# A change to a kernel

A Trainium2 kernel in raw Bass. Each change is traced through the code before it is run; then its result is given, and at the end why.

## The inputs

From the reference program:

~~~python
kernel_name = 'mk_recurrent_d2_jaxref_r8_e3ce61'
~~~

The reference program's inputs, by name, type and shape:

~~~text
L0_attn_x: float32 [16, 256, 128]
L0_attn_phazor: float32 [128, 2]
L0_attn_phazor_init: float32 [128, 2]
L0_attn_last_conv_re: float32 [128]
L0_attn_last_conv_im: float32 [128]
L0_ffn_router_w: float32 [128, 32]
L0_ffn_w_gate: float32 [32, 128, 96]
L0_ffn_w_up: float32 [32, 128, 96]
L0_ffn_w_down: float32 [32, 96, 128]
L0_ffn_sh_gate: float32 [128, 256]
L0_ffn_sh_up: float32 [128, 256]
L0_ffn_sh_down: float32 [256, 128]
L0_ffn_sh_gate_w: float32 [128, 1]
L1_attn_wq: float32 [128, 128]
L1_attn_bq: float32 [128]
L1_attn_wk: float32 [128, 128]
L1_attn_bk: float32 [128]
L1_attn_wv: float32 [128, 128]
L1_attn_bv: float32 [128]
L1_ffn_w_gate: float32 [8, 128]
L1_ffn_w_fc: float32 [8, 64, 128]
L1_ffn_w_proj: float32 [8, 128, 64]
~~~

## The kernel

This version passes the check below. Parts that the changes do not touch are left out, as marked.

~~~python
from contextlib import ExitStack
import concourse.bass as bass
from concourse import mybir
ALU = mybir.AluOpType
ACT = mybir.ActivationFunctionType
AX = mybir.AxisListType
F32 = mybir.dt.float32
BF16 = mybir.dt.bfloat16
I32 = mybir.dt.int32
U32 = mybir.dt.uint32
P = 128
SEQ = 256
NSEQ = 16
NT = NSEQ * SEQ // P
# ... lines 15 to 20 stand in the diff
CH1 = E1 * I1 // P
NH = 2
HT = NT // NH
ST = -(-(HT * P * TOP0 + E0 * (P - 1)) // P // GT) * GT
SG = ST // GT
FSEQ = NSEQ // 2
# ... lines 27 to 30 left out
EPS = 1e-5
SCALE = float(P) ** -0.5
class Chain:
    def __init__(self, eng, sem):
        self.eng, self.sem, self.n, self.base = eng, sem, 0, 0
    def mark(self, ins):
        self.n += 1
        ins.then_inc(self.sem, 1)
        return self.base + self.n
    def after(self, mark):
        self.eng.wait_ge(self.sem, mark)
    def link(self, ins):
        self.after(self.mark(ins))
    def link_beside(self, step, count):
        done = [0]
        def link(ins):
            m = self.mark(ins)
            if done[0] < count:
                step(done[0])
                done[0] += 1
            self.after(m)
# ... lines 52 to 62 stand in the diff
    for k, (first, count) in enumerate(BATCHES[1:], 1):
        if turned(b - 2) == first + count - 1:
            return k
    return None
# ... lines 67 to 70 left out
def rsqrt_steps(nc, link, y, v, h):
    w = y.shape[-1]
    yi, vi, half, t = y.bitcast(I32), v.bitcast(I32), h[:, 0:w], h[:, w:2 * w]
    link(nc.vector.tensor_scalar(yi, vi, 1, None, ALU.logical_shift_right))
    nc.vector.tensor_scalar(half, v, -0.5, None, ALU.mult)
    link(nc.vector.tensor_scalar(yi, yi, -1.0, float(0x5F3759DF), ALU.mult, ALU.add))
    for _ in range(3):
        link(nc.vector.tensor_tensor(t, y, y, ALU.mult))
        link(nc.vector.tensor_tensor(t, t, half, ALU.mult))
# ... lines 80 to 86 stand in the diff
    x_rows = x.rearrange("b (t p) d -> p (b t) d", p=P)
    out_rows = out.rearrange("b (t p) d -> b p t d", p=P)
    ctx = ExitStack()
    with ctx:
        def sb(name, shape, dt=F32):
            return ctx.enter_context(nc.sbuf_tensor(name, shape, dt))
# ... lines 93 to 107 stand in the diff
        shg = sb("shg", [P, ISH])
        shu = sb("shu", [P, ISH])
        shd = sb("shd", [P, ISH // P, P])
        sh_gate_t = sb("sh_gate_t", [P, NT])
        raw1 = sb("raw1", [P, 3, P])
        raw_fc = sb("raw_fc", [P, CH1, P])
# ... lines 114 to 116 left out
        fcT = sb("fcT", [P, CH1, P])
        prT = sb("prT", [P, CH1, P])
# ... lines 119 to 124 left out
        zeros = sb("zeros", [P, 2048])
# ... lines 126 to 144 left out
        top8_i = sb("top8_i", [P, HT, 8], U32)
        top_f = sb("top_f", [P, HT * TOP0])
        tw = sb("tw", [P, HT, TOP0])
        tsum = sb("tsum", [P, HT])
        onehot = sb("onehot", [P, HT * TOP0, E0])
        picked = sb("picked", [P, HT * TOP0, E0], BF16)
        route_tmp = sb("route_tmp", [P, 4, HT * E0])
        tot_em = route_tmp[:, 0, :].rearrange("p (e t) -> p e t", e=E0)
        cum_em = route_tmp[:, 1, :].rearrange("p (e t) -> p e t", e=E0)
        pos = route_tmp[:, 2, :].rearrange("p (t e) -> p t e", t=HT)
        not_first = route_tmp[:, 3, :].rearrange("p (e t) -> p e t", e=E0)
        cnt_i = sb("cnt_i", [P, E0], I32)
        tiles_e = sb("tiles_e", [P, E0])
        tile_end = sb("tile_end", [P, E0])
        tile_cmp = sb("tile_cmp", [P, E0])
        tile_ex = sb("tile_ex", [P, 1])
        slot_i = sb("slot_i", [P, HT * TOP0], I32)
        slot_a = sb("slot_a", [P, HT * TOP0], I32)
# ... lines 163 to 186 stand in the diff
        r1 = sb("r1", [P, 4])
        t1 = sb("t1", [P, 8])
        qk_sb = hs_h[0]
        v_sb = decay_t1[:].rearrange("p (a d) -> p a d", a=2)
        lg1 = sb("lg1", [P, NT, E1])
        g8, g8_i = top8[:, 0:BT, :], top8_i[:, 0:BT, :]
# ... lines 193 to 211 left out
        ps = ctx.enter_context(nc.psum_tensor("ps", [P, 8, 512], F32))
        def bank(n, width=512):
            return ps[:, n, 0:width]
# ... lines 215 to 219 left out
        zero_set = sem("zero_set")
        filled = [sem(f"filled{r}") for r in range(NH)]
# ... lines 222 to 237 left out
        ex_ready = sem("ex_ready")
        exT_row = sem("exT_row")
        routed = sem("routed")
        slots_ready = sem("slots_ready")
        sent = [sem(f"sent{r}") for r in range(NH)]
# ... lines 243 to 250 left out
        sh_done = sem("sh_done")
# ... lines 252 to 254 left out
        rows_in = [sem(f"rows_in{u}") for u in range(4)]
# ... lines 256 to 259 left out
        e_act = sem("e_act")
        e_aT = sem("e_aT")
        e_aTs = sem("e_aTs")
# ... lines 263 to 271 stand in the diff
        c_xn_kept = sem("c_xn_kept")
        c_lg = sem("c_lg")
        c_lgs = sem("c_lgs")
# ... lines 275 to 299 left out
        N_FILL = 6
        RANKS_AFTER, IDS_AFTER = 2, 4
        N = NH * SG
        def half_starts(n):
            return n % SG == 0
        def half_ends(n):
            return n % SG == SG - 1
# ... lines 307 to 314 left out
        def _(sp):
            for t, (a, b, src) in enumerate(((0, 2, phazor), (2, 4, phazor_init),
                                             (4, 5, last_re.rearrange("(d a) -> d a", a=1)),
                                             (5, 6, last_im.rearrange("(d a) -> d a", a=1)))):
                sp.dma_start(phz[:, a:b], src).then_inc(phz_in, 16)
# ... lines 320 to 322 left out
            sp.dma_start(rw[:, 0:E0], router_w).then_inc(rw_in, 16)
            sp.dma_start(rw[:, E0:E0 + 1], sh_gate_w).then_inc(rw_in, 16)
            n = 0
            for dst, src in (
# ... lines 327 to 336 left out
                (raw_fc[:], w_fc.rearrange("(c e) i h -> (e i) c h", c=CH1)),
                (raw_pr[:], w_proj.rearrange("e h i -> h e i")),
            ):
                sp.dma_start(dst, src).then_inc(w_in, 16)
                n += 1
            assert n == N_W
            sp.wait_ge(pool_c, 7)
            for k in (1, 2):
                sp.dma_start(expert_sel[k * E1:(k + 1) * E1, :, :], expert_sel[0:E1, :, :]).then_inc(sel_in, 16)
            sp.wait_ge(zero_set, 1)
# ... lines 347 to 354 stand in the diff
                    sp.dma_start(w_dn[:].rearrange("i (e h) -> i e h", e=E0),
                                 w_down.rearrange("e i h -> i e h")).then_inc(we_in, 16)
            def store(r, it, slot):
                sp.wait_ge(e_out, r * SG + it + 1)
                sp.dma_start(expert_groups[r][bass.ds(it, 1), :, :].rearrange("a p n -> (a p) n"),
                             eo[slot]).then_inc(e_stored[slot], 16)
# ... lines 361 to 367 stand in the diff
                    for s in range(4):
                        store(r - 1, SG - 4 + s, s)
                sp.wait_ge(sent[r], 16 * HT * TOP0)
                for s in range(4):
                    load(r, s, s)
                with sp.Fori(1, SG // 4) as i:
                    for s in range(4):
                        load(r, i * 4 + s, s)
                        store(r, (i - 1) * 4 + s, s)
            def load_xn(b, u):
                if isinstance(b, int) and b < 2:
# ... lines 379 to 385 stand in the diff
                             fin[u]).then_inc(stored[u], 16)
            load_xn(0, 0)
            load_xn(1, 1)
            for s in range(4):
                store(NH - 1, SG - 4 + s, s)
            with sp.Fori(0, NSEQ // 2 - 1) as i:
# ... lines 392 to 394 left out
            for u in range(2):
                store_out(NSEQ - 2 + u, u)
            for s in range(2):
                sp.wait_ge(stored[s], 16 * NSEQ // 2)
        @block.gpsimd
        def _(pool):
            chain = Chain(pool, pool_link)
# ... lines 402 to 415 left out
            g.tensor_copy(ident_bf[:], ident[:]).then_inc(pool_c, 1)
# ... lines 417 to 419 left out
            g.affine_select(out=expert_sel[0:E1], in_=expert_sel[0:E1], compare_op=ALU.is_ge, fill=0.0,
                            base=I1 - 1, pattern=[[-P, CH1], [-1, P]], channel_multiplier=I1).then_inc(pool_c, 1)
# ... lines 422 to 446 left out
            chain.link(scaled(tab_tmp[:], trig[:, 1, 1:SEQ + 1], phz[:, 5:6]))
            chain.link(g.tensor_tensor(past[:], past[:], tab_tmp[:], ALU.subtract))
            pool.wait_ge(exp_ready, 2)
            g.tensor_tensor(past[:], past[:], decay_t1[:], ALU.mult)
            chain.link(scaled(decay[:], decay[:], cs[:, 4:5]))
            g.memset(decay[:, :, 0:1], 0.0).then_inc(tables, 1)
            for r in range(NH):
                pool.wait_ge(filled[r], 16 * N_FILL)
                for t in range(HT):
                    if t in (0, GT):
                        pool.wait_ge(slots_ready, r * 2 + 1 + t // GT)
                    for k in range(TOP0):
# ... lines 459 to 477 stand in the diff
            pe.wait_ge(rw_in, 32)
            def logits_of(it):
                pe.wait_ge(xT_sb, it + 1)
                if it >= 2:
                    pe.wait_ge(lg_sb, it - 1)
                for j in range(GT):
                    mm = pe.matmul(ps[:, 2 + it % 2, j * (E0 + 1):(j + 1) * (E0 + 1)],
                                   xnT[:, (it * GT + j) * P:(it * GT + j + 1) * P], rw[:], start=True, stop=True)
                mm.then_inc(lg_ps, 1)
            def ranks(r):
                pe.wait_ge(pool_c, 7)
                w = GT * E0
                for g in range(HT // GT):
                    pe.wait_ge(picked_ready, r * HT // GT + g + 1)
                    of = picked[:, g * GT * TOP0:(g + 1) * GT * TOP0, :].rearrange("p (t k) e -> p t k e", k=TOP0)
                    for to, rows_before in ((6, not_before), (7, ones_bf)):
                        for k in range(TOP0):
                            mm = pe.matmul(ps[:, to, g * w:(g + 1) * w], rows_before[:], of[:, :, k, :],
                                           start=(k == 0), stop=(k == TOP0 - 1))
# ... lines 497 to 503 stand in the diff
                    if it >= 2:
                        pe.wait_ge(xT_sb, it - 1)
                    for j in range(GT):
                        mm = pe.transpose(ps[:, it % 2, j * P:(j + 1) * P], xn_tok[:, it * GT + j, :], ident[:])
                    mm.then_inc(xT_ps, 1)
                    if it % (NG // NH):
                        logits_of(it - 1)
                logits_of((r + 1) * NG // NH - 1)
# ... lines 512 to 514 left out
            pe.wait_ge(lg_sb, NG // NH)
            for j in range(3):
                last = pe.transpose(ps[:, 2, j * P:(j + 1) * P], raw1[:, j, :], ident[:])
            last.then_inc(wT_ps, 1)
            for j in range(CH1):
                last = pe.transpose(ps[:, 3, j * P:(j + 1) * P], raw_fc[:, j, :], ident[:])
            last.then_inc(wT_ps, 1)
            for j in range(CH1):
                last = pe.transpose(ps[:, 4, j * P:(j + 1) * P],
                                    raw_pr[:].rearrange("h e i -> h (e i)")[:, j * P:(j + 1) * P], ident[:])
            last.then_inc(wT_ps, 1)
            pe.transpose(ps[:, 5, 0:E1], raw_g1[:], ident[0:E1, 0:E1])
            pe.matmul(ps[:, 5, P:2 * P], ones[0:1, :], bv_r[:], start=True, stop=True).then_inc(wT_ps, 1)
# ... lines 528 to 540 left out
            def shared_out(it, u):
                pe.wait_ge(sh_hid, it + 1)
                if not (isinstance(it, int) and it < 2):
                    pe.wait_ge(sh_done, it - 1)
# ... lines 545 to 577 left out
            pe.wait_ge(sh_done, NSEQ)
            pe.wait_ge(we_in, 48)
            pe.wait_ge(routed, NH)
            for b in range(EARLY, PRE):
                turn_s(b)
            def ids(at):
                _, v = nc.values_load_multi_w_load_instructions(
                    tile_expert[0:1, bass.ds(at, GT)], engines=[mybir.EngineType.PE], min_val=0, max_val=E0 - 1,
                    skip_runtime_bounds_check_because="VectorE clamps the ids to E0 - 1")
                return v
            def rows_T(n, slot, fills, first=False):
                pe.wait_ge(rows_in[slot], fills * 16)
# ... lines 590 to 596 stand in the diff
                if not first:
                    pe.wait_ge(e_aTs, n)
                for j in range(GT):
                    mm = pe.transpose(ps[0:I0, 5, j * P:(j + 1) * P], act[u][:, j, :], ident[:])
                mm.then_inc(e_aT, 1)
            def down(n, u, e, first=False):
                pe.wait_ge(e_aTs, n + 1)
                if not first:
                    pe.wait_ge(e_out, n)
                for j in range(GT):
                    mm = pe.matmul(ps[:, 6, j * P:(j + 1) * P], actT[u][:, j * P:(j + 1) * P],
                                   w_dn[:, bass.ds(e[j] * P, P)], start=True, stop=True)
                mm.then_inc(e_dn, 1)
# ... lines 610 to 624 left out
            def gate_logits(p):
                pe.wait_ge(c_xn_kept, p + 1)
# ... lines 627 to 654 left out
            for n in range(N):
                q, step = norm_step(n)
# ... lines 657 to 666 left out
            pe.wait_ge(e_out, N)
            pe.wait_ge(c_lgs, FSEQ // 2 - 1)
# ... lines 669 to 685 left out
            for b in range(NSEQ):
                u = b % 2
                pe.wait_ge(xr_in[u], 16 * (b // 2 + 1))
# ... lines 689 to 743 left out
        def _(sc):
            a = nc.scalar
            chain = Chain(sc, act_link)
            sc.wait_ge(mag_ready, 1)
            sc.wait_ge(pool_c, 7)
            a.activation(cs[:, 4:5], cs[:, 3:4], ACT.Exp).then_inc(exp_ready, 1)
            a.activation(decay_t1[:], iota_t1[:], ACT.Exp, scale=cs[:, 3:4]).then_inc(exp_ready, 1)
            def copy_logits(it):
                sc.wait_ge(lg_ps, it + 1)
                a.copy(logits[:, it * GT:(it + 1) * GT, :].rearrange("p t e -> p (t e)"),
                       bank(2 + it % 2, GT * (E0 + 1))).then_inc(lg_sb, 1)
            def exp_top(r):
                sc.wait_ge(tw_in, r + 1)
                a.activation(tw[:], tw[:], ACT.Exp).then_inc(tw_exp, 1)
            def copy_half(r):
                for it in range(r * NG // NH, (r + 1) * NG // NH):
                    sc.wait_ge(xT_ps, it + 1)
                    a.copy(xnT[:, it * GW:(it + 1) * GW], bank(it % 2)).then_inc(xT_sb, 1)
# ... lines 762 to 764 left out
                sc.wait_ge(lg_sb, (r + 1) * NG // NH)
# ... lines 766 to 769 left out
            sc.wait_ge(wT_ps, 4)
            a.copy(w1T[:].rearrange("p a b -> p (a b)"), bank(2, 384)).then_inc(wT_sb, 1)
            a.copy(fcT[:].rearrange("p a b -> p (a b)"), bank(3)).then_inc(wT_sb, 1)
            a.copy(prT[:].rearrange("p a b -> p (a b)"), bank(4)).then_inc(wT_sb, 1)
            a.copy(g1T[:], bank(5, E1))
            a.copy(bv_all[:], ps[:, 5, P:2 * P]).then_inc(wT_sb, 1)
            def stage_s(it, u):
                sc.wait_ge(sh_ps, it + 1)
                if it >= 2:
                    sc.wait_ge(sh_hid, it - 1)
                a.activation(hs_t[u][:].rearrange("p a t -> p (a t)"), bank(2 * u), ACT.Silu).then_inc(sh_silu, 1)
            def copy_s(b):
                sc.wait_ge(s_ps, b + 1)
                a.copy(xnT[:, bass.ds(b * SEQ, SEQ)], ps[:, 7, 0:SEQ]).then_inc(s_tok, 1)
# ... lines 784 to 793 left out
            def copy_xT(n, u):
                sc.wait_ge(e_xT, n + 1)
                if not (isinstance(n, int) and n < 2):
                    sc.wait_ge(e_gu, n - 1)
                a.copy(exT[u], bank(0)).then_inc(e_xTs, 1)
            def silu_gate(n, u):
                sc.wait_ge(e_gu, n + 1)
                if not (isinstance(n, int) and n < 2):
                    sc.wait_ge(e_act, n - 1)
                a.activation(sg[u][:].rearrange("p (a b) i -> p a b i", a=2),
                             ps[:, 1 + 2 * u:3 + 2 * u, :].rearrange("p a (b i) -> p a b i", b=2)[:, :, :, 0:I0],
                             ACT.Silu).then_inc(e_sg, 1)
            def copy_out(n, slot, rnd):
# ... lines 807 to 813 stand in the diff
                sc.wait_ge(e_aT, n + 1)
# ... lines 815 to 827 stand in the diff
            def logits_between(p, count):
                sc.wait_ge(c_lg, count)
                copy_gate_logits(p)
            def start_half(n):
                copy_xT(n, n % 2)
                copy_xT(n + 1, (n + 1) % 2)
                silu_gate(n, n % 2)
# ... lines 835 to 848 stand in the diff
            def tanh_gates(k):
                sc.wait_ge(d_gd, k + 1)
                a.activation(gth[:], gd[:], ACT.Tanh, scale=0.5).then_inc(d_gth, 1)
            for n in range(N):
                q, step = norm_step(n)
                turn = after = None
                if turned_s(n) is not None:
                    turn = lambda: copy_s(turned_s(n))
                if q == 0 and step == 0:
                    sc.wait_ge(sent[0], 16 * HT * TOP0)
                if q and step == 1:
                    turn = lambda: copy_xn(q - 1)
                if q and step == 2:
                    turn = lambda: logits_between(q - 1, q)
                if step == 2:
                    after = lambda: silu_f(q)
                if step == 0 and q == FSEQ // 2 - 1:
                    after = lambda: tanh_gates(0)
                if half_starts(n):
                    start_half(n)
# ... lines 869 to 876 stand in the diff
                    sc.wait_ge(d_fin, b)
                a.activation(mth[:], bank(3, SEQ), ACT.Tanh, scale=0.5).then_inc(d_mth, 1)
            for b in range(NSEQ):
                u = b % 2
                sc.wait_ge(d_qk, b + 1)
                if b:
                    sc.wait_ge(d_s, b)
                for j in range(2):
                    last = a.activation(qk_sb[:, j, :], ps[:, 2, j * SEQ:(j + 1) * SEQ], ACT.Identity,
                                        bias=bqk[:, j:j + 1])
                last.then_inc(d_qks, 1)
                sc.wait_ge(d_v, b + 1)
                if b:
                    sc.wait_ge(d_o, b)
                if turned(b - 2) is not None:
                    copy_gate_logits(turned(b - 2))
                a.copy(v_sb, ps[:, 7, 0:SEQ].rearrange("p (a d) -> p a d", a=2)).then_inc(d_vs, 1)
                sc.wait_ge(d_nmx, b + 1)
                for j in range(2):
                    last = a.activation(pr[:, j, :], ps[:, 6, j * SEQ:(j + 1) * SEQ], ACT.Exp,
                                        bias=nmx[:, j:j + 1], scale=SCALE, accum_out=den[:, j:j + 1])
                last.then_inc(d_p, 1)
                batch, place = batch_of(b)
                if place == 0:
                    sc.wait_ge(d_gT, batch + 1)
# ... lines 902 to 904 left out
                sc.wait_ge(d_h, b + 1)
                if b >= 2:
                    sc.wait_ge(d_moe, b - 1)
                a.activation(hg[u], ps[:, 4:6, :].rearrange("p a (b n) -> p (a b) n", b=2),
                             ACT.Gelu).then_inc(d_hg, 1)
                sc.wait_ge(d_pT, b + 1)
                a.copy(pT[:].rearrange("p a b -> p (a b)"), bank(2)).then_inc(d_pTs, 1)
                if b:
                    tanh_moe(b - 1, b == 1)
                if gated(b) is not None:
                    tanh_gates(gated(b))
                if turned(b + 1) is not None:
                    tanh_f(turned(b + 1))
                if turned(b - 1) is not None:
                    copy_xn(turned(b - 1))
            tanh_moe(NSEQ - 1, False)
        @block.vector
        def _(dve):
# ... lines 923 to 929 stand in the diff
                return v.bn_stats(stats[:, t, :], x_tok[:, t, :])
            def norm0(r, beside=None):
                beside = beside or (lambda k: None)
                T0, T1 = r * HT, (r + 1) * HT
                for t in range(max(T0, stats_done), T1):
                    last = row_stats(t)
                    if t % 4 == 3:
                        beside((t - T0) // 4)
                link(last)
                m, va, t = mean[:, T0:T1], var[:, T0:T1], rtmp[:, 0:HT]
                s = stats[:, T0:T1, :]
# ... lines 941 to 948 left out
                for t in range(T0, T1):
                    last = v.tensor_scalar(xn_tok[:, t, :], x_tok[:, t, :], mean[:, t:t + 1], rstd[:, t:t + 1],
                                           ALU.subtract, ALU.mult)
                    if t % GT == GT - 1:
                        last.then_inc(xn_ready, 1)
                        beside(4 + (t - T0) // 4)
            def route(r, beside=None):
                beside = beside or (lambda k: None)
                T0 = r * HT
# ... lines 958 to 960 left out
                for g in range(HT // GT):
                    tiles = slice(g * GT, (g + 1) * GT)
                    dve.wait_ge(lg_sb, r * HT // GT + g + 1)
                    for t in range(g * GT, (g + 1) * GT):
                        last = v.max(top8[:, t, :], logits[:, T0 + t, 0:E0])
                    link(last)
                    for t in range(g * GT, (g + 1) * GT):
                        last = v.max_index(top8_i[:, t, :], top8[:, t, :], logits[:, T0 + t, 0:E0])
                    link(last)
                    if g == HT // GT - 1:
                        v.tensor_tensor(tw[:], top8[:, :, 0:TOP0], top8[:, :, 0:1].to_broadcast([P, HT, TOP0]),
                                        ALU.subtract).then_inc(tw_in, 1)
                    v.tensor_tensor(pk4[:, tiles, :, :], experts, top8_i[:, tiles, 0:TOP0]
                                    .rearrange("p t (k a) -> p t k a", a=1).to_broadcast([P, GT, TOP0, E0]),
                                    ALU.is_equal).then_inc(picked_ready, 1)
                    beside(g)
# ... lines 977 to 983 stand in the diff
                link(v.tensor_tensor_scan(cum_em.rearrange("p e t -> p (e t)"), not_first.rearrange("p e t -> p (e t)"),
                                          tot_em.rearrange("p e t -> p (e t)"), 0.0, ALU.mult, ALU.add))
                beside(4)
                link(v.tensor_scalar(cnt_i[:], cum_em[:, :, HT - 1], float(P - 1), None, ALU.add))
                link(v.tensor_scalar(cnt_i[:], cnt_i[:], 7, None, ALU.logical_shift_right))
                link(v.tensor_copy(tiles_e[:], cnt_i[:]))
                link(v.tensor_tensor_scan(tile_end[:], ones[:, 0:E0], tiles_e[:], 0.0, ALU.mult, ALU.add))
                link(v.tensor_tensor(tiles_e[:], tile_end[:], tiles_e[:], ALU.subtract))
                link(v.tensor_scalar(tiles_e[:], tiles_e[:], float(P), None, ALU.mult))
                link(v.tensor_tensor(cum_em, cum_em,
                                     tiles_e[:].rearrange("p (e a) -> p e a", a=1).to_broadcast([P, E0, HT]), ALU.add))
                link(v.tensor_tensor(pos, bank(6).rearrange("p (t e) -> p t e", t=HT),
                                     cum_em.rearrange("p e t -> p t e"), ALU.add))
                for c, (a, b) in enumerate(((0, GT), (GT, HT))):
                    for k in range(TOP0):
                        last = v.tensor_tensor(oh4[:, a:b, k, :], pk4[:, a:b, k, :], pos[:, a:b, :], ALU.mult)
                    link(last)
                    beside(5 + 2 * c)
                    of = slice(a * TOP0, b * TOP0)
                    link(v.tensor_reduce(top_f[:, of], onehot[:, of, :], AX.X, ALU.add))
                    sl = slot_of[:, (T0 + a) * TOP0:(T0 + b) * TOP0]
# ... lines 1005 to 1007 left out
                    link(v.tensor_tensor(sl, sl, slot_a[:, of], ALU.add))
                    link(v.tensor_scalar(slot_a[:, of], slot_i[:, of], 7, GT - 1, ALU.logical_shift_right, ALU.bitwise_and))
                    v.tensor_tensor(sl, sl, slot_a[:, of], ALU.add).then_inc(slots_ready, 1)
# ... lines 1011 to 1019 stand in the diff
            lk = chain.link_beside(row_stats, stats_done)
            lk(v.tensor_tensor(cs[:, 9:10], phz[:, 1:2], phz[:, 1:2], ALU.mult))
            lk(v.scalar_tensor_tensor(out=cs[:, 0:1], in0=phz[:, 0:1], scalar=phz[:, 0:1], in1=cs[:, 9:10],
                                        op0=ALU.mult, op1=ALU.add))
            rsqrt_steps(nc, lk, cs[:, 13:14], cs[:, 0:1], cs[:, 14:16])
            v.tensor_scalar(cs[:, 1:3], phz[:, 0:2], cs[:, 13:14], None, ALU.mult)
            lk(v.tensor_tensor(cs[:, 3:4], cs[:, 0:1], cs[:, 13:14], ALU.mult))
# ... lines 1027 to 1029 left out
            v.memset(ones[:], 1.0)
# ... lines 1031 to 1034 left out
            def shared_hidden(it):
# ... lines 1036 to 1039 left out
                v.tensor_tensor(hs_h[u][:].rearrange("p a t -> p (a t)"), hs_t[u][:].rearrange("p a t -> p (a t)"),
                                bank(2 * u + 1), ALU.mult).then_inc(sh_hid, 1)
            def shared_gated(it):
                dve.wait_ge(sh_dn, it + 1)
                v.tensor_tensor(sh_tok[:, it * 2:it * 2 + 2, :],
                                ps[:, 4 + it % 2, 0:SEQ].rearrange("p (a d) -> p a d", a=2),
                                sh_gate_t[:, it * 2:it * 2 + 2].rearrange("p (n a) -> p n a", a=1)
                                .to_broadcast([P, 2, P]), ALU.mult).then_inc(sh_done, 1)
# ... lines 1048 to 1053 left out
            def recurrence(it, turn):
                xg = xnT[:, bass.ds(it * SEQ, SEQ)]
                flat = rec[:].rearrange("p a t -> p (a t)")
# ... lines 1057 to 1063 left out
                else:
# ... lines 1065 to 1067 left out
                    v.tensor_tensor(s_rec[:], rec[:, 0, :], past[:], ALU.add).then_inc(recurred, 1)
# ... lines 1069 to 1078 left out
            shared_gated(NSEQ - 1)
# ... lines 1080 to 1082 left out
            def hidden(n, u):
                dve.wait_ge(e_sg, n + 1)
                if not (isinstance(n, int) and n < 2):
                    dve.wait_ge(e_aT, n - 1)
                v.tensor_tensor(act[u][:].rearrange("p (a b) i -> p a b i", a=2),
# ... lines 1088 to 1124 stand in the diff
                link(last)
# ... lines 1126 to 1136 stand in the diff
                for j in range(4):
                    last = v.tensor_scalar(xn1[:, j, :], row(p * 2, j), mv1[:, j, 0:1], r1[:, j:j + 1],
                                           ALU.subtract, ALU.mult)
                last.then_inc(c_xn, 1)
            def each(w, nt):
                return w.rearrange("p (t a) -> p t a", a=1).to_broadcast([P, nt, E1])
            def top_gates(k):
# ... lines 1144 to 1146 left out
                for t in range(nt):
                    last = v.max(g8[:, t, :], lg1[:, 4 * first + t, :])
                link(last)
                for t in range(nt):
                    last = v.max_index(g8_i[:, t, :], g8[:, t, :], lg1[:, 4 * first + t, :])
# ... lines 1152 to 1154 left out
            def make_gates(k):
# ... lines 1156 to 1159 left out
                link(v.tensor_tensor(gb, experts, each(g8_f[:, 0:nt, 1], nt), ALU.is_equal))
                dve.wait_ge(d_gth, k + 1)
                v.tensor_scalar(gw2[:, 0:nt, 0], gth[:, 0:nt], 0.5, 0.5, ALU.mult, ALU.add)
                link(v.tensor_scalar(gw2[:, 0:nt, 1], gth[:, 0:nt], -0.5, 0.5, ALU.mult, ALU.add))
                v.tensor_tensor(ga, ga, each(gw2[:, 0:nt, 0], nt), ALU.mult)
                link(v.tensor_tensor(gb, gb, each(gw2[:, 0:nt, 1], nt), ALU.mult))
                link(v.tensor_tensor(ga, ga, gb, ALU.add))
                if k:
                    dve.wait_ge(d_gT, k)
                with nc.allow_low_precision("three bfloat16 parts hold a float32 exactly"):
                    link(v.tensor_copy(pa[:, :, 0, :], ga))
# ... lines 1171 to 1176 stand in the diff
                b = turned_s(n + 1)
                if b is not None:
                    recurrence(b, 0)
                elif turned_s(n) is not None:
                    recurrence(turned_s(n), 1)
                if q and step == 0:
# ... lines 1183 to 1199 stand in the diff
                dve.wait_ge(d_mth, b + 1)
                link(v.scalar_tensor_tensor(out=mg[:].rearrange("p a d -> p (a d)"), in0=mth[:], scalar=1.0,
                                            in1=bank(3, SEQ), op0=ALU.add, op1=ALU.mult))
# ... lines 1203 to 1206 left out
                v.scalar_tensor_tensor(out=fin[u], in0=mg[:], scalar=0.5, in1=x_tok[:, bass.ds(b * 2, 2), :],
                                       op0=ALU.mult, op1=ALU.add).then_inc(d_fin, 1)
            for b in range(NSEQ):
                u = b % 2
                dve.wait_ge(d_s, b + 1)
                link(v.tensor_reduce(mx[:], ps[:, 6, :].rearrange("p (a n) -> p a n", a=2), AX.X, ALU.max))
                v.tensor_scalar(nmx[:], mx[:], -SCALE, None, ALU.mult).then_inc(d_nmx, 1)
                if gated(b - 1) is not None:
                    make_gates(gated(b - 1))
                if turned(b) is not None:
                    stats1(turned(b))
# ... lines 1218 to 1226 stand in the diff
                    dve.wait_ge(d_gb, b + 1)
                    dve.wait_ge(d_hg, b + 1)
                    v.tensor_tensor(hg[u], hg[u], ps[:, 0:2, :].rearrange("p a (b n) -> p (a b) n", b=2),
# ... lines 1230 to 1232 left out
                def weigh_output():
                    dve.wait_ge(d_o, b + 1)
                    for j in range(2):
                        last = v.scalar_tensor_tensor(out=o_sb[u][:, j, :], in0=ps[:, 6, j * P:(j + 1) * P],
                                                      scalar=rden[:, j:j + 1], in1=bv_all[:], op0=ALU.mult, op1=ALU.add)
                    last.then_inc(d_os, 1)
# ... lines 1239 to 1254 left out
def kernel(**inputs):
# ... lines 1256 to 1261 left out
    for name in _INS:
        a = _np.ascontiguousarray(inputs[name])
        arrays[f"in_{name}_dram"] = a
        args.append(nc.dram_tensor(f"in_{name}_dram", a.shape, _mybir.dt.from_np(a.dtype), kind="ExternalInput").ap())
    for i, (shape, dtype) in enumerate(_OUTS):
        dt = _mybir.dt.from_np(_np.dtype(dtype))
        args.append(nc.dram_tensor(f"out_{i}_dram", shape, dt, kind="ExternalOutput").ap())
# ... lines 1269 to 1272 left out
~~~

## The check

Each version is built for the chip and then run in the instruction-level simulator with its race detector on. The run must end, and the outputs must be finite and agree with the reference within bounds. A version can fail by a data race, a semaphore race, a deadlock, NaN or inf, wrong values, a read of memory that it has not written, or a refusal by the build. The simulator fills memory that was never written with NaN and refuses most reads of bytes that still belong to an earlier tile.

## Change 1, to the kernel above

~~~diff
--- before.py
+++ after.py
@@ -15,6 +15,7 @@
 GT = 4
 NG = NT // GT
 GW = GT * P
+RW = P + 8
 E0, I0, TOP0 = 32, 96, 4
 ISH = 256
 E1, I1 = 8, 64
@@ -52,11 +53,6 @@
         return link
 def turned(b):
     return NORM_AT.get(b)
-def summed(b):
-    for ahead in (2, 1):
-        if b >= 0 and turned(b + ahead) is not None:
-            return 2 * turned(b + ahead) + 2 - ahead
-    return None
 def gated(b):
     if b == -1:
         return 0
@@ -80,7 +76,7 @@
         link(nc.vector.scalar_tensor_tensor(out=y, in0=t, scalar=1.5, in1=y, op0=ALU.add, op1=ALU.mult))
 def build(nc, x, phazor, phazor_init, last_re, last_im, router_w, w_gate, w_up, w_down, sh_gate, sh_up,
           sh_down, sh_gate_w, wq, bq, wk, bk, wv, bv, w_gate1, w_fc, w_proj, out):
-    slot_rows = [nc.dram_tensor(f"slot_rows{r}", [ST * P, P], F32, kind="Internal").ap() for r in range(NH)]
+    slot_rows = [nc.dram_tensor(f"slot_rows{r}", [ST * P, RW], F32, kind="Internal").ap() for r in range(NH)]
     expert_rows = [nc.dram_tensor(f"expert_rows{r}", [ST * P, P], F32, kind="Internal").ap() for r in range(NH)]
     slot_groups = [t.rearrange("(g p j) d -> g p (j d)", p=P, j=GT) for t in slot_rows]
     expert_groups = [t.rearrange("(g p j) d -> g p (j d)", p=P, j=GT) for t in expert_rows]
@@ -93,15 +89,19 @@
         def sem(name):
             return ctx.enter_context(nc.semaphore(name))
         x_tok = sb("x_tok", [P, NT, P])
-        xn_tok = sb("xn_tok", [P, NT, P])
+        sent_rows = sb("sent_rows", [P, NT, RW])
+        xn_tok = sent_rows[:, :, 0:P]
+        top_w = sent_rows[:, :, P:P + TOP0]
+        top_e = sent_rows[:, :, P + TOP0:RW]
         xnT = sb("xnT", [P, NT * P])
         sh_tok = sb("sh_tok", [P, NT, P])
         w_gu = sb("w_gu", [P, E0, 2 * I0])
         w_dn = sb("w_dn", [I0, E0 * P])
         logits = sb("logits", [P, NT, E0 + 1])
-        top_w = sb("top_w", [P, NT * TOP0])
         slot_of = sb("slot_of", [P, NT * TOP0], I32)
         tile_expert = sb("tile_expert", [1, NH * ST], I32)
+        expert_of = sb("expert_of", [P, NH * ST])
+        expert_diag = sb("expert_diag", [ST, ST])
         ident = sb("ident", [P, P])
         ones = sb("ones", [P, P])
         rw = sb("rw", [P, E0 + 1])
@@ -163,24 +163,22 @@
         hs_t = [sb(f"hs_t{u}", [P, 2, SEQ]) for u in range(2)]
         hs_h = [sb(f"hs_h{u}", [P, 2, SEQ]) for u in range(2)]
         rec = sb("rec", [P, 2, SEQ])
-        rows_4 = sb("rows_4", [P, 4, GT * P])
-        rows = [rows_4[:, u, :] for u in range(4)]
+        rows_4 = sb("rows_4", [P, 4 * GT * RW])
+        rows = [rows_4[:, u * GT * RW:(u + 1) * GT * RW].rearrange("p (j d) -> p j d", d=RW) for u in range(4)]
+        picks = sb("picks", [P, GT, TOP0])
+        row_w = [sb(f"row_w{u}", [P, GT]) for u in range(4)]
         eo = [zeros[:, u * GT * P:(u + 1) * GT * P] for u in range(4)]
         exT = [raw_fc[:].rearrange("p c d -> p (c d)"), raw_pr[:].rearrange("p e i -> p (e i)")]
         sg = [sb(f"sg{u}", [P, GT, I0]) for u in range(2)]
         act = [sb(f"act{u}", [P, GT, I0]) for u in range(2)]
         actT = [sb(f"actT{u}", [I0, GT * P]) for u in range(2)]
-        gath = [buf[:, u * 2 * TOP0 * P:(u + 1) * 2 * TOP0 * P].rearrange("p (n d) -> p n d", d=P)
-                for buf in (onehot[:].rearrange("p n e -> p (n e)"), route_tmp[:].rearrange("p a n -> p (a n)"))
-                for u in range(2)]
-        hg = [rows_4[:, 2 * u:2 * u + 2, :].rearrange("p a (b n) -> p (a b) n", n=SEQ) for u in range(2)]
+        hg = [rows_4[:, u * CH1 * SEQ:(u + 1) * CH1 * SEQ].rearrange("p (c n) -> p c n", n=SEQ) for u in range(2)]
         s_rec = tab_tmp
         xn1 = rec[:].rearrange("p c (a d) -> p (c a) d", d=P)
         xn1T = [hs_t[0][:, u, :] for u in range(2)]
         xn1T_pair = decay[:].rearrange("p a t -> p (a t)")
         f_sb = trig[:].rearrange("p a t -> p (a t)")[:, 0:2 * SEQ].rearrange("p (a d) -> p a d", d=P)
         f_act = out_cs[:].rearrange("p c (a d) -> p (c a) d", d=P)
-        f_w = [sb(f"f_w{u}", [P, 2 * TOP0]) for u in range(2)]
         st1 = sb("st1", [P, 4, 6])
         mv1 = sb("mv1", [P, 4, 2])
         v1 = sb("v1", [P, 4])
@@ -263,9 +261,10 @@
         e_dn = sem("e_dn")
         e_out = sem("e_out")
         e_stored = [sem(f"e_stored{u}") for u in range(4)]
-        g_in = [sem(f"g_in{u}") for u in range(4)]
+        e_row_w = sem("e_row_w")
+        g_in = [sem(f"g_in{j}") for j in range(GT)]
         xr_in = [sem(f"xr_in{u}") for u in range(2)]
-        c_f = sem("c_f")
+        c_mixed = sem("c_mixed")
         c_fact = sem("c_fact")
         c_xn = sem("c_xn")
         c_xnT = sem("c_xnT")
@@ -347,8 +346,8 @@
             for r in range(NH):
                 flat = slot_rows[r].rearrange("(p c a n) d -> p c a (n d)", p=P, c=N_FILL, n=GT)
                 for c in range(N_FILL):
-                    sp.dma_start(flat[:, c, :, :], zeros[:, 0:GW].rearrange("p (a n) -> p a n", a=1)
-                                 .to_broadcast([P, ST // GT // N_FILL, GW])).then_inc(filled[r], 16)
+                    sp.dma_start(flat[:, c, :, :], zeros[:, 0:GT * RW].rearrange("p (a n) -> p a n", a=1)
+                                 .to_broadcast([P, ST // GT // N_FILL, GT * RW])).then_inc(filled[r], 16)
                 if r == 0:
                     sp.dma_start(w_gu[:, :, 0:I0], w_gate.rearrange("e h i -> h e i")).then_inc(we_in, 16)
                     sp.dma_start(w_gu[:, :, I0:2 * I0], w_up.rearrange("e h i -> h e i")).then_inc(we_in, 16)
@@ -361,7 +360,8 @@
             def load(r, it, slot):
                 if not (isinstance(it, int) and it < 4 and r == 0):
                     sp.wait_ge(e_xT, r * SG + it - 4 + 1)
-                sp.dma_start(rows[slot], slot_groups[r][bass.ds(it, 1), :, :]
+                    sp.wait_ge(e_row_w, r * SG + it - 4 + 1)
+                sp.dma_start(rows[slot].rearrange("p j d -> p (j d)"), slot_groups[r][bass.ds(it, 1), :, :]
                              .rearrange("a p n -> (a p) n")).then_inc(rows_in[slot], 16)
             for r in range(NH):
                 if r:
@@ -379,7 +379,8 @@
                     sp.wait_ge(c_xn_kept, 1)
                 else:
                     sp.wait_ge(d_h, b - 1)
-                sp.dma_start(xn1T[u], xn_tok[:, bass.ds(b * 2, 2), :].rearrange("p a d -> p (a d)")).then_inc(xr_in[u], 16)
+                sp.dma_start(xn1T[u].rearrange("p (a d) -> p a d", d=P),
+                             xn_tok[:, bass.ds(b * 2, 2), :]).then_inc(xr_in[u], 16)
             def store_out(b, u):
                 sp.wait_ge(d_fin, b + 1)
                 sp.dma_start(out_rows[bass.ds(b, 1), :, :, :].rearrange("a p t d -> (a p) t d"),
@@ -459,19 +460,22 @@
                         n = (r * HT + t) * TOP0 + k
                         g.indirect_dma_start(
                             out=slot_rows[r], out_offset=bass.IndirectOffsetOnAxis(ap=slot_of[:, n:n + 1], axis=0),
-                            in_=xn_tok[:, r * HT + t, :], in_offset=None).then_inc(sent[r], 16)
-            for b in range(NSEQ):
-                r = b // (NSEQ // NH)
-                if b % (NSEQ // NH) == 0:
+                            in_=sent_rows[:, r * HT + t, :], in_offset=None).then_inc(sent[r], 16)
+            pool.wait_ge(sh_done, NSEQ)
+            for p in range(NSEQ // 2):
+                r = p // (FSEQ // NH)
+                if p % (FSEQ // NH) == 0:
                     for u in range(4):
                         pool.wait_ge(e_stored[u], 16 * (r + 1) * SG // 4)
-                if b >= 4:
-                    pool.wait_ge(c_f, b - 3)
-                for j in range(2 * TOP0):
-                    n = b * 2 * TOP0 + j
-                    g.indirect_dma_start(
-                        out=gath[b % 4][:, j, :], out_offset=None, in_=expert_rows[r],
-                        in_offset=bass.IndirectOffsetOnAxis(ap=slot_of[:, n:n + 1], axis=0)).then_inc(g_in[b % 4], 16)
+                for k in range(TOP0):
+                    for j in range(GT):
+                        n = (p * GT + j) * TOP0 + k
+                        if k:
+                            pool.wait_ge(g_in[j], 16 * (p * TOP0 + k))
+                        g.indirect_dma_start(
+                            out=sh_tok[:, p * GT + j, :], out_offset=None, in_=expert_rows[r],
+                            in_offset=bass.IndirectOffsetOnAxis(ap=slot_of[:, n:n + 1], axis=0),
+                            compute_op=ALU.add).then_inc(g_in[j], 16)
         @block.tensor
         def _(pe):
             pe.wait_ge(pool_c, 1)
@@ -497,7 +501,7 @@
                 mm.then_inc(rank_ps, 1)
             def tile_ids(r):
                 pe.wait_ge(ex_ready, r + 1)
-                pe.transpose(ps[0:1, 7, 0:ST], tile_ex[0:ST, :], ident[0:ST, 0:ST]).then_inc(exT_row, 1)
+                pe.matmul(ps[:, 7, 0:ST], ones[0:ST, :], expert_diag[:], start=True, stop=True).then_inc(exT_row, 1)
             def turn_half(r):
                 for it in range(r * NG // NH, (r + 1) * NG // NH):
                     pe.wait_ge(xn_ready, it + 1)
@@ -590,7 +594,7 @@
                 if not first:
                     pe.wait_ge(e_xTs, n)
                 for j in range(GT):
-                    mm = pe.transpose(ps[:, 0, j * P:(j + 1) * P], rows[slot][:, j * P:(j + 1) * P], ident[:])
+                    mm = pe.transpose(ps[:, 0, j * P:(j + 1) * P], rows[slot][:, j, 0:P], ident[:])
                 mm.then_inc(e_xT, 1)
             def act_T(n, u, first=False):
                 pe.wait_ge(e_act, n + 1)
@@ -807,7 +811,11 @@
                 sc.wait_ge(e_dn, n + 1)
                 if not (isinstance(rnd, int) and rnd == 0):
                     sc.wait_ge(e_stored[slot], rnd * 16)
-                a.copy(eo[slot], bank(6)).then_inc(e_out, 1)
+                sc.wait_ge(e_row_w, n + 1)
+                for j in range(GT):
+                    last = a.activation(eo[slot][:, j * P:(j + 1) * P], ps[:, 6, j * P:(j + 1) * P], ACT.Identity,
+                                        scale=row_w[slot][:, j:j + 1])
+                last.then_inc(e_out, 1)
             for r in range(NH):
                 sc.wait_ge(filled[r], 16 * N_FILL)
             def copy_aT(n, u):
@@ -815,13 +823,19 @@
                 if not (isinstance(n, int) and n < 2):
                     sc.wait_ge(e_dn, n - 1)
                 a.copy(actT[u][:], ps[0:I0, 5, :]).then_inc(e_aTs, 1)
+            def summed_up(p):
+                for j in range(GT):
+                    sc.wait_ge(g_in[j], 16 * TOP0 * (p + 1))
+                if p:
+                    sc.wait_ge(c_mixed, p)
             def silu_f(p):
-                sc.wait_ge(c_f, 2 * p + 2)
-                a.activation(f_act, f_sb, ACT.Silu).then_inc(c_fact, 1)
+                summed_up(p)
+                a.activation(f_act, sh_tok[:, p * GT:(p + 1) * GT, :], ACT.Silu).then_inc(c_fact, 1)
             def copy_xn(p):
                 sc.wait_ge(c_xnT, p + 1)
                 a.copy(xn1T_pair, bank(7))
-                a.copy(xn_tok[:, bass.ds(p * 4, 4), :].rearrange("p a d -> p (a d)"), bank(7)).then_inc(c_xn_kept, 1)
+                a.copy(xn_tok[:, bass.ds(p * 4, 4), :],
+                       bank(7).rearrange("p (a d) -> p a d", d=P)).then_inc(c_xn_kept, 1)
             def copy_gate_logits(p):
                 a.copy(lg1[:, bass.ds(p * 4, 4), :].rearrange("p a e -> p (a e)"),
                        ps[:, 7, 2 * SEQ - 4 * E1:2 * SEQ]).then_inc(c_lgs, 1)
@@ -835,14 +849,14 @@
             def stage_e(n, turn=None, after=None):
                 if not half_ends(n) and not half_ends(n + 1):
                     copy_xT(n + 2, n % 2)
-                if not half_starts(n):
+                if not half_starts(n) and n < SG:
                     copy_out(n - 1, (n - 1) % 4, (n - 1) // 4)
                 copy_aT(n, n % 2)
                 if turn is not None:
                     turn()
                 if not half_ends(n):
                     silu_gate(n + 1, (n + 1) % 2)
-                if half_ends(n):
+                if half_ends(n) and n < SG:
                     copy_out(n, n % 4, n // 4)
                 if after is not None:
                     after()
@@ -869,8 +883,8 @@
                 stage_e(n, turn, after)
             sc.wait_ge(sent[1], 16 * HT * TOP0)
             def tanh_f(p):
-                sc.wait_ge(c_f, 2 * p + 2)
-                a.activation(f_act, f_sb, ACT.Tanh, scale=0.5).then_inc(c_fact, 1)
+                summed_up(p)
+                a.activation(f_act, sh_tok[:, p * GT:(p + 1) * GT, :], ACT.Tanh, scale=0.5).then_inc(c_fact, 1)
             def tanh_moe(b, first):
                 sc.wait_ge(d_moe, b + 1)
                 if not first:
@@ -923,7 +937,7 @@
             v = nc.vector
             chain = Chain(dve, dve_link)
             link = chain.link
-            v.memset(zeros[:, 0:GW], 0.0).then_inc(zero_set, 1)
+            v.memset(zeros[:, 0:GT * RW], 0.0).then_inc(zero_set, 1)
             def row_stats(t):
                 if t % GT == 0:
                     dve.wait_ge(x_in[t // GT], 16)
@@ -977,7 +991,8 @@
                 dve.wait_ge(tw_exp, r + 1)
                 link(v.tensor_reduce(tsum[:], tw[:], AX.X, ALU.add))
                 link(v.reciprocal(tsum[:], tsum[:]))
-                v.tensor_tensor(top_w[:, T0 * TOP0:(T0 + HT) * TOP0].rearrange("p (t k) -> p t k", k=TOP0), tw[:],
+                v.tensor_copy(top_e[:, T0:T0 + HT, :], top8_i[:, :, 0:TOP0])
+                v.tensor_tensor(top_w[:, T0:T0 + HT, :], tw[:],
                                 tsum[:].rearrange("p (t a) -> p t a", a=1).to_broadcast([P, HT, TOP0]), ALU.mult)
                 dve.wait_ge(rank_ps, r + 1)
                 link(v.tensor_copy(tot_em, bank(7).rearrange("p (t e) -> p e t", t=HT)))
@@ -1011,9 +1026,12 @@
                     if c == 0:
                         link(v.tensor_scalar(tile_cmp[0:ST, :], tile_end[0:ST, :], iota_p[0:ST, 0:1], None, ALU.is_le))
                         link(v.tensor_reduce(tile_ex[0:ST, :], tile_cmp[0:ST, :], AX.X, ALU.add))
-                        v.tensor_scalar(tile_ex[0:ST, :], tile_ex[0:ST, :], float(E0 - 1), None, ALU.min).then_inc(ex_ready, 1)
+                        link(v.tensor_scalar(tile_ex[0:ST, :], tile_ex[0:ST, :], float(E0 - 1), None, ALU.min))
+                        v.tensor_scalar(expert_diag[:], ident[0:ST, 0:ST], tile_ex[0:ST, 0:1], None,
+                                        ALU.mult).then_inc(ex_ready, 1)
                         beside(6)
                 dve.wait_ge(exT_row, r + 1)
+                v.tensor_copy(expert_of[:, r * ST:(r + 1) * ST], ps[:, 7, 0:ST])
                 v.tensor_copy(tile_expert[:, r * ST:(r + 1) * ST], ps[0:1, 7, 0:ST]).then_inc(routed, 1)
             dve.wait_ge(phz_in, 64)
             stats_done = HT - 2
@@ -1088,37 +1106,42 @@
                                 sg[u][:].rearrange("p (a b) i -> p a b i", a=2),
                                 ps[:, 1 + 2 * u:3 + 2 * u, :].rearrange("p a (b i) -> p a b i", b=2)[:, :, :, I0:2 * I0],
                                 ALU.mult).then_inc(e_act, 1)
-            def sum_step(b, n, marks):
-                w, j, k = f_w[b % 2], n % 2, n // 2
-                if n == 0:
-                    link(v.tensor_copy(w[:], top_w[:, b * 2 * TOP0:(b + 1) * 2 * TOP0]))
-                    dve.wait_ge(g_in[b % 4], 16 * 2 * TOP0 * (b // 4 + 1))
-                into = f_sb[:, 2 * (b % 2) + j, :]
-                if k:
-                    chain.after(marks[n - 2])
-                ins = v.scalar_tensor_tensor(out=into, in0=gath[b % 4][:, j * TOP0 + k, :],
-                                             scalar=w[:, j * TOP0 + k:j * TOP0 + k + 1],
-                                             in1=into if k else sh_tok[:, b * 2 + j, :], op0=ALU.mult, op1=ALU.add)
-                if k < TOP0 - 1:
-                    marks.append(chain.mark(ins))
-                elif j:
-                    ins.then_inc(c_f, 1)
-            def sum_experts(b):
-                marks = []
-                for n in range(2 * TOP0):
-                    sum_step(b, n, marks)
+            def row_weights(n):
+                slot = n % 4
+                if n:
+                    dve.wait_ge(e_row_w, n)
+                dve.wait_ge(rows_in[slot], 16 * (n // 4 + 1))
+                link(v.tensor_tensor(picks[:], rows[slot][:, :, P + TOP0:RW],
+                                     expert_of[:, n * GT:(n + 1) * GT].rearrange("p (j a) -> p j a", a=1)
+                                     .to_broadcast([P, GT, TOP0]), ALU.is_equal))
+                link(v.tensor_tensor(picks[:], picks[:], rows[slot][:, :, P:P + TOP0], ALU.mult))
+                if n >= 4:
+                    dve.wait_ge(e_out, n - 3)
+                v.tensor_reduce(row_w[slot][:], picks[:], AX.X, ALU.add).then_inc(e_row_w, 1)
+            def copy_out(n):
+                slot = n % 4
+                dve.wait_ge(e_dn, n + 1)
+                dve.wait_ge(e_row_w, n + 1)
+                dve.wait_ge(e_stored[slot], n // 4 * 16)
+                v.tensor_tensor(eo[slot].rearrange("p (j d) -> p j d", d=P), ps[:, 6, :].rearrange("p (j d) -> p j d", d=P),
+                                row_w[slot][:].rearrange("p (j a) -> p j a", a=1).to_broadcast([P, GT, P]),
+                                ALU.mult).then_inc(e_out, 1)
             def row(b, j):
                 return x_tok[:, b * 2 + j, :]
             def mix(p, tanh):
                 dve.wait_ge(c_fact, p + 1)
                 if tanh:
-                    link(v.scalar_tensor_tensor(out=f_sb, in0=f_act, scalar=1.0, in1=f_sb, op0=ALU.add, op1=ALU.mult))
+                    for j in range(GT):
+                        dve.wait_ge(g_in[j], 16 * TOP0 * (p + 1))
+                    link(v.scalar_tensor_tensor(out=f_sb, in0=f_act, scalar=1.0, in1=sh_tok[:, p * GT:(p + 1) * GT, :],
+                                                op0=ALU.add, op1=ALU.mult))
                 dve.wait_ge(s_tok, NSEQ)
                 link(v.tensor_tensor(f_sb, f_sb if tanh else f_act, xnT[:, p * 2 * SEQ:(p + 1) * 2 * SEQ]
                                      .rearrange("p (a d) -> p a d", d=P), ALU.mult))
                 xb = x_tok[:, p * 4:(p + 1) * 4, :]
-                link(v.scalar_tensor_tensor(out=xb, in0=f_sb, scalar=0.5 if tanh else 1.0, in1=xb,
-                                            op0=ALU.mult, op1=ALU.add))
+                v.scalar_tensor_tensor(out=xb, in0=f_sb, scalar=0.5 if tanh else 1.0, in1=xb,
+                                       op0=ALU.mult, op1=ALU.add).then_inc(c_mixed, 1)
+                dve.wait_ge(c_mixed, p + 1)
             def stats1(p):
                 for j in range(4):
                     last = v.bn_stats(st1[:, j, :], row(p * 2, j))
@@ -1126,11 +1149,9 @@
                 for j in range(4):
                     last = v.bn_aggr(mv1[:, j, :], st1[:, j, :])
                 link(last)
-            def rstd1(beside=None):
-                marks = []
-                lk = link if beside is None else chain.link_beside(lambda n: sum_step(beside, n, marks), 2 * TOP0)
-                lk(v.tensor_scalar(v1[:], mv1[:, :, 1], EPS, None, ALU.add))
-                rsqrt_steps(nc, lk, r1[:], v1[:], t1[:])
+            def rstd1():
+                link(v.tensor_scalar(v1[:], mv1[:, :, 1], EPS, None, ALU.add))
+                rsqrt_steps(nc, link, r1[:], v1[:], t1[:])
             def norm1(p):
                 if p:
                     dve.wait_ge(c_xnT, p)
@@ -1171,6 +1192,7 @@
                     link(v.tensor_tensor(ga, ga, pa[:, :, 0, :], ALU.subtract))
                     link(v.tensor_copy(pa[:, :, 1, :], ga))
                     v.tensor_tensor(pa[:, :, 2, :], ga, pa[:, :, 1, :], ALU.subtract).then_inc(d_gate, 1)
+            row_weights(0)
             hidden(0, 0)
             for n in range(N):
                 q, step = norm_step(n)
@@ -1183,17 +1205,17 @@
                     norm1(q - 1)
                 if q == FSEQ // 2 - 1 and step == 0:
                     top_gates(0)
-                if step == 1:
-                    sum_experts(2 * q)
-                if step == 2:
-                    sum_experts(2 * q + 1)
                 if step == 3:
                     mix(q, False)
                     stats1(q)
                 if step == 4:
                     rstd1()
+                if n >= SG and not half_starts(n):
+                    copy_out(n - 1)
                 if n + 1 < N:
+                    row_weights(n + 1)
                     hidden(n + 1, (n + 1) % 2)
+            copy_out(N - 1)
             rstd1()
             norm1(FSEQ // 2 - 1)
             def finish(b, u, first, used):
@@ -1218,9 +1240,7 @@
                 if gated(b) is not None:
                     top_gates(gated(b))
                 if turned(b) is not None:
-                    rstd1(summed(b))
-                elif summed(b) is not None:
-                    sum_experts(summed(b))
+                    rstd1()
                 dve.wait_ge(d_p, b + 1)
                 link(v.reciprocal(rden[:], den[:]))
                 def gate_hidden():
~~~

### Trace

1. Hunks in order.
 - `RW = P + 8` = 136; `summed` removed.
 - `slot_rows` gets 136 columns. `sent_rows` [128, 32, 136] holds `xn_tok`, `top_w` and `top_e`. `expert_of` and `expert_diag` are new.
 - `rows_4` becomes 4 x 544 columns. `picks` and `row_w` are new, `gath` and `f_w` go, `hg` is re-sliced.
 - Semaphores: `e_row_w`, `c_mixed`, `g_in[j]` per tile j; `c_f` goes.
 - SP: the fill is 544 wide, `load` gains a wait, `load_xn` takes a strided source.
 - Pool: scatter sends 136-element rows; the gather becomes an accumulating DMA into `sh_tok`.
 - PE: `tile_ids` becomes a matmul into bank 7; `rows_T` reads `rows[slot][:, j, 0:P]`.
 - ACT: `copy_out` scales by `row_w`, only for n < SG; `silu_f` and `tanh_f` read `sh_tok`.
 - DVE: `row_weights`, its own `copy_out` for n >= SG, a changed `mix`, no `sum_experts`.

2. Constants. HT = 16; (8192 + 32*127)/128 rounds up to 96, so ST = 96, SG = 24, N = 48, FSEQ = 8. The fill source has 544 columns and the middle count is 96/4/6 = 4; P*6*4*4 = 12288 = ST*P rows. The memset now covers all 544 columns that the fill reads. Columns 512 to 543 are also in `eo[1]`, but ACT waits `filled[r]` for both halves before any `copy_out`. This closes. Padding rows carry weight 0, so their `row_w` is 0.

3. Are `top_w` and `top_e` written before the scatter? `v.tensor_copy(top_e..., top8_i...)` and the `top_w` multiply come on VectorE before the `slots_ready` increment, with linked instructions between. Pool waits `slots_ready` at t = 0 and t = GT. The linked `max_index` wrote `top8_i`. Ids up to 31 are exact as fp32, so the later `is_equal` works.

4. `tile_ids`. `ones[0:96, :]` against diagonal [96, 96] gives `tile_ex[n]` on every partition, in 96 columns of one bank. `expert_diag` is written after a link on `tile_ex`, and its increment is `ex_ready`. Bank 7's rank counts were read by the linked `tot_em` copy before that. The two copies out wait `exT_row`, and PE waits `routed` before `ids`. For r = 1 `ranks` is held by `picked_ready`, which comes from later VectorE work. This closes on the printed lines.

5. `rows` reuse. Tile n is in slot n % 4. `load` for n = 24 waits `e_xT` >= 21 and `e_row_w` >= 21, meaning tile 20 has been both transposed and weighed. `row_weights(24)` waits `rows_in[0]` >= 112: six loads of the first half plus one. Only one load per slot is in flight because each waits for the consumers of the last. `row_w[slot]` is rewritten at n >= 4 only after `e_out` >= n - 3, so after the copy of tile n - 4. This closes.

6. `e_out` now has two incrementing engines. Can ACT's 24th and VectorE's 25th interchange? ACT copies 0 to 23: n - 1 for n = 1..23, then 23 at the half end. VectorE copies 24 to 46 at n = 25..47, then 47. `row_weights(24)` waits for tile 24's load, which SP issues after `store(0, 23, 3)`, which waits `e_out` >= 24. So VectorE's first increment is behind ACT's last. This closes with an order.

7. Is there a cycle at the half boundary? `row_weights(24)`, in trip 23, waits on SP, which waits on ACT's `copy_out(23)`. That needs `e_dn` 24 and `e_row_w` 24; `row_weights(23)` and `hidden(23)` ran in trip 22. No cycle. In trip 30 `copy_out(29)` needs `down(29)`, whose `e_aTs` comes from ACT's stage 29 and whose `hidden(29)` ran in trip 28. PE's order of calls is left out; the printed waits show no cycle.

8. `hg` has 2 x 1024 columns inside 2176. At b = 0 ACT waits `d_nmx`, from VectorE after all `row_weights`. This closes.

9. Accumulating gathers. Pool waits `sh_done` >= 16, so all `shared_gated` writes are in, then `e_stored` >= 96 per slot for the first half. For one tile, k = 1 waits `g_in[j]` >= 16*(4p + 1), so the additions to one row set are serial. The Trainium skill's DMA page requires that wait for accumulating DMAs and allows accumulation only from GpSimd; both are met.

10. Now the consumers. `summed_up(p)` waits `g_in[j]` >= `16 * TOP0 * (p + 1)`: 64 for p = 0. Which DMAs increment `g_in[0]`? For p = 0: k = 0, 1, 2, 3; then p = 1, k = 0. Before k = 3 Pool has waited for 48. After issuing k = 3 for j = 0..3, it goes to p = 1, k = 0, j = 0. Does anything hold it there? `if k:` skips the wait at k = 0, and the `e_stored` wait runs only when `p % 4 == 0`. Nothing waits for 64, nor for `c_mixed`.

11. So p = 0, k = 3 and p = 1, k = 0 can be in flight together on `g_in[0]`, both counted from 48. ACT's wait for 64 can be met partly or wholly by increments of p = 1, k = 0. The skill's DMA page says that the increment arrives as 16 independent +1 writes, that two DMAs in flight on one semaphore let such a wait pass early, and that one issuing queue gives no completion order. Could the target be the whole total, which would be harmless? At 64 it is not: the total is 64 * 8 = 512. The pool wait at p = 1, k = 1 asks for 80 and covers both DMAs, but it does not hold ACT.

12. The removed code: `gath[b % 4]` used `g_in[b % 4]` with `pool.wait_ge(c_f, b - 3)`, so the next batch on that semaphore was issued only after the consumer had passed. That guard went with `c_f`, and `c_mixed` is waited on only by ACT and VectorE. p = 3 to 4 is held by `e_stored` for the second half, which orders stores but not `g_in`; the other crossings have no extra wait at all.

13. `mix(p, True)` repeats the same targets on VectorE, with the same ambiguity for p = 4 to 6. `f_act` and `f_sb` reuse is guarded by `c_mixed`, and `x_tok` readback by the self-wait on `c_mixed`. An early pass would also let ACT read `sh_tok` tile 0 while the k = 3 accumulate writes it, so the data race is a consequence of the same missing order.

14. Space: growth is about 1024 + 768 + 384 + 512 bytes plus small tiles, less `top_w` and `f_w`; the total cannot be formed.

15. Weighing. Routing, weights, slot reuse and the `e_out` handover close. One fault remains: `g_in[j]` is shared by the last addition of pass p and the first of pass p + 1, while ACT waits for a value between. It exists from p = 0 on. The doubt is whether the detector treats one Pool queue's increments as ordered. The forecast is a semaphore race on `g_in`.

Verdict before the run: it fails with a semaphore race (chance of passing: 27 in 100).

### Result

The version failed with a semaphore race.

~~~text
SemaphoreRace: Activation (I-7487) waits for semaphore $167 g_in0 >= 64, which can be met by Pool (I-875) (incremented it to 16), Pool (I-888) (incremented it to 32), Pool (I-904) (incremented it to 48), Pool (I-920) (incremented it to 64) and also by Pool (I-875) (incremented it to 16), Pool (I-888) (incremented it to 32), Pool (I-904) (incremented it to 48), Pool (I-920) (incremented it to 64), Pool (I-935) (incremented it to 80), Pool (I-948) (incremented it to 96), Pool (I-964) (incremented it to 112), Pool (I-995) (incremented it to 144): on hardware the wait may pass after either.
~~~

## Trying a fix

Steps 10 and 11 found this: Activation's `g_in0 >= 64` counts pass 0, ending at I-920, while I-935 (80) is issued behind `if k:` without a wait. Pool must wait for each tile's whole previous pass, which protects both the ACT and VectorE consumers.

~~~diff
--- before.py
+++ after.py
@@ -471,5 +471,5 @@
                     for j in range(GT):
                         n = (p * GT + j) * TOP0 + k
-                        if k:
+                        if p or k:
                             pool.wait_ge(g_in[j], 16 * (p * TOP0 + k))
                         g.indirect_dma_start(
~~~

At k = 0 of pass p the wait asks for 64 * p, so every later increment on `g_in[j]` is ordered after all those that a consumer of pass p - 1 counts. One DMA per `g_in[j]` stays in flight. Pool waits only on its own earlier DMAs, so no cycle arises. Remaining risks are a second fault hidden in the weighing or the `e_out` handover, and the unformed space total; the simulator had reached the race check, which makes space unlikely. Chance of passing: 80 in 100.

The patched version passed the check.

The patched version passed the check, and was not run on a chip. The patch cures the fault: `if p or k:` keeps one addition in flight per `g_in[j]`. It gives up the overlap between tile j's last addition of a pass and its first of the next. The forecast's "Pool waits only on its own earlier DMAs" fits the added waits alone: Pool also waits for `sh_done` and `e_stored`.

## Why change 1 failed

The rule, from the message and the Trainium skill's DMA page: a wait for a count must not be reachable by a different set of increments. An increment that the wait does not count is safe when it is ordered after the wait, or after the increments that the wait counts. Before the change, `pool.wait_ge(c_f, b - 3)` gave the first kind of order; the patch gives the second.

The fault is real on a chip too: by that page 16 engines post their increments independently, so Activation could read `sh_tok` before the last addition has landed (not run).

The trace in hindsight. The forecast before the run was right, by the right cause. Steps 10 and 11 decided it, and the message settles step 15's doubt about one Pool queue.

Step 12 is likely false in "orders stores but not `g_in`": that `e_stored` wait needs 192 per slot, hence VectorE's `copy_out(N - 1)`. `mix(3, False)`, which waits `c_fact` >= 4, likely precedes it inside the loop, because `rstd1()` and `norm1(FSEQ // 2 - 1)` come right after that copy. So the crossing from p = 3 to 4 was likely held; `norm_step` is left out. Step 7 rested on PE order left out; the pass of the patched version supports it.

To carry over. When a change turns consumer-gated gathers into DMAs that count on one semaphore per tile, check the first DMA of each new round as well as the later ones within a round. It must be ordered after the consumer's wait for the previous round, or after all the increments that this wait counts.
